# A change to a kernel

A Trainium2 kernel in raw Bass. Each change is traced through the code before it is run; then its result is given, and at the end why.

## The inputs

The reference program's inputs, by name, type and shape:

~~~text
x: float32 [2, 2048, 512]
ctx_1024: float32 [2, 77, 512]
L0_attn_Wz: float32 [4, 512, 128]
L0_attn_bz: float32 [4, 128]
L0_attn_Wh: float32 [4, 512, 128]
L0_attn_bh: float32 [4, 128]
L0_attn_Wg: float32 [512, 512]
L0_attn_bg: float32 [512]
L0_xattn_Wq: float32 [512, 512]
L0_xattn_bq: float32 [512]
L0_xattn_Wk: float32 [512, 512]
L0_xattn_bk: float32 [512]
L0_xattn_Wv: float32 [512, 512]
L0_xattn_bv: float32 [512]
L0_xattn_Wo: float32 [512, 512]
L0_xattn_bo: float32 [512]
L0_ffn_gate_W: float32 [512, 4]
L0_ffn_gate_b: float32 [4]
L0_ffn_W1: float32 [4, 512, 512]
L0_ffn_b1: float32 [4, 512]
L0_ffn_g1: float32 [4, 512]
L0_ffn_be1: float32 [4, 512]
L0_ffn_W2: float32 [4, 512, 512]
L0_ffn_b2: float32 [4, 512]
L0_ffn_g2: float32 [4, 512]
L0_ffn_be2: float32 [4, 512]
~~~

## The kernel

This version passes the check below. Parts that the changes do not touch are left out, as marked.

~~~python
from contextlib import ExitStack
import numpy as np
import concourse.bass as bass
from concourse import mybir
F32, F32R, I32 = mybir.dt.float32, mybir.dt.float32r, mybir.dt.int32
ACT = mybir.ActivationFunctionType
ALU = mybir.AluOpType
AX = mybir.AxisListType
P = 128
B, S, D = 2, 2048, 512
T = B * S
KC = D // P
CH = 512
TPC = CH // P
NCH = T // CH
NT = T // P
CPB = S // CH
NH, DH = 16, 32
HPG = P // DH
SK = 77
GK = HPG * SK
NE = 4
EPS = 1e-5
# ... lines 24 to 29 stand in the diff
PLANNED = max(EARLY, NSLOT - EARLY)
FRONT = 18
HI, LO = 0, 1
SQ = 32
ROUTE_CHOSEN, ROUTE_COUNTED, ROUTE_SHIFTED, ROUTE_WEIGHED, NROUTE = 7, 11, 13, 21, 28
TERMS = ((HI, HI), (HI, LO), (LO, HI))
ROW_BZ, ROW_BH, ROW_BG, ROW_BQ, ROW_BK, ROW_G1, ROW_BE1 = 0, 4, 8, 12, 16, 20, 36
NROWS = 52
TABW = NE * REG // P
def need(engine, semaphore, value):
    if isinstance(value, int) and value <= 0:
        return
    engine.wait_ge(semaphore, value)
def need_alone(engine, semaphore, value, passed):
    need(engine, semaphore, value)
    engine.sem_inc(passed, 1)
def decoder_layer(nc, io, out, scratch_kind="Internal"):
    ctx = ExitStack()
    with ctx:
        def sb(name, shape, dt):
            return ctx.enter_context(nc.sbuf_tensor(name, shape, dt))
        def sem(name):
            return ctx.enter_context(nc.semaphore(name))
        def sems(names):
            return [sem(n) for n in names.split()]
        def dram(name, shape, dt):
            return nc.dram_tensor(name, shape, dt, kind=scratch_kind).ap()
        x1_d = dram("x1_rows", [T, D], F32)
# ... lines 58 to 124 left out
        tile_slots = f_at(24, 2 * NSLOT).bitcast(I32).rearrange("p (i w) -> p i w", w=2)
# ... lines 126 to 130 left out
        before = sb("before", [P, P], F32)
# ... lines 132 to 156 left out
        kth = sb("kth_of", [P, 2, TPC, NE], F32)
        counts = sb("counts", [P, TPC + 1, NE], F32)
        pos = sb("positions", [P, TPC, NE], F32)
        kval = sb("kth_value", [P, 2, 2, TPC], F32)
        slot_ix = [sb(f"slot_rows{i}", [P, 2, TPC], I32) for i in range(2)]
        payload = [sb(f"slot_payload{i}", [P, TPC, 2, 2], I32) for i in range(2)]
        base_scale = sb("base_scale", [P, TPC], F32)
        base_shift = sb("base_shift", [P, TPC], F32)
        plan_e = sb("plan_experts", [P, NSLOT + 3], I32)
        plan_row = sb("plan_rows", [P, NSLOT], I32)
        plan_around = sb("plan_arounds", [P, (NSLOT + 1) // 2], I32)
        warm = sb("table_warm", [P, 1], F32)[:, :]
        tile_no = sb("tile_numbers", [P, PLANNED], F32)
        tile_ge = sb("tile_behind", [P, NE - 1, PLANNED], F32)
        tile_e = sb("tile_experts", [P, PLANNED], F32)
        tile_row = sb("tile_rows", [P, PLANNED], F32)
        tile_int = sb("tile_ints", [P, PLANNED], I32)
        total = sb("expert_totals", [P, NE], F32)
        total_i = sb("expert_total_ints", [P, NE], I32)
        tiles = sb("expert_tiles", [P, NE], F32)
        taken = sb("expert_tiles_taken", [P, NE], F32)
        first = sb("expert_first_tile", [P, NE], F32)
        jump = sb("expert_row_jump", [P, NE], F32)
        gix = [sb(f"gather_rows{i}", [P, 1], I32) for i in range(2)]
        six = [sb(f"scatter_rows{i}", [P, 1], I32) for i in range(2)]
        c_st = sb("moe_stats", [P, 2, 6], F32)
        c_mv = sb("moe_mean_var", [P, 2, 2], F32)
# ... lines 184 to 189 stand in the diff
        st1 = sb("ln1_stats", [P, TPC, 6], F32)
        mv1 = sb("ln1_mean_var", [P, TPC, 2], F32)
        ve1 = sb("ln1_var_eps", [P, TPC], F32)
        rs1 = sb("ln1_rstd", [P, TPC], F32)
        st2 = sb("ln2_stats", [P, TPC, 6], F32)
        mv2 = sb("ln2_mean_var", [P, TPC, 2], F32)
        mean2 = sb("ln2_mean", [P, NT], F32)
        ve2 = sb("ln2_var_eps", [P, NT], F32)
        rs2 = sb("ln2_rstd", [P, NT], F32)
        ps = ctx.enter_context(nc.psum_tensor("banks", [P, 8, CH], F32))
        mm_bank = [ps[:, i, :] for i in (2, 3)]
        s_banks = ps[:, 4:8, 0:GK]
        t_bank = [ps[:, i, :] for i in (0, 1)]
        z_bank = [ps[:, i, :] for i in (2, 3)]
        h_bank = [ps[:, i, :] for i in (4, 5)]
        g_bank = [ps[:, i, :] for i in (6, 7)]
        k_bank = z_bank + g_bank[::-1]
        cx_bank, m1_bank, m2_bank = ([ps[:, i, :] for i in pair] for pair in ((4, 5), (6, 3), (1, 7)))
        ch_bank, wb_bank, tail_bank = (ps[:, i, :] for i in (2, 0, 7))
        (const_ready, prow_in, ptr_done, pcol_ready, ctx_in, wk_in, wv_in, wz_in, wh_in, wg_in,
         w_hi, w_lo, ctxT_done, ctxT_hi, ctxT_lo, k_done, k_hi, k_lo, v_done, v_ready,
         zero_out, v_out, kzero, k_placed, pool_step, dve_passed, pool_passed) = sems(
            "const_ready prow_in ptr_done pcol_ready ctx_in wk_in wv_in wz_in wh_in wg_in "
            "w_hi w_lo ctxT_done ctxT_hi ctxT_lo k_done k_hi k_lo v_done v_ready "
            "zero_out v_out kzero k_placed pool_step dve_passed pool_passed")
        (x_in, ln1_stat, ln1_aggr, ln1_eps, ln1_rstd, xn_ready, a_t_done, xnT_hi, a_t_read, z_done,
         h_done, z_ready, b_ready, a_ready, h_ready, carry_ready, hT_hi, hT_lo, g_done, gate_ready, gh_ready,
         x1_out, ln2_stat, ln2_aggr, ln2_eps, ln2_rstd, split_hi, split_lo, split_out) = sems(
            "x_in ln1_stat ln1_aggr ln1_eps ln1_rstd xn_ready a_t_done xnT_hi a_t_read z_done "
            "h_done z_ready b_ready a_ready h_ready carry_ready hT_hi hT_lo g_done gate_ready gh_ready "
            "x1_out ln2_stat ln2_aggr ln2_eps ln2_rstd split_hi split_lo split_out")
        (consts_done, gw_in, bo_in, x1_in, v_in, mask_ready, x1n_ready, x1b_ready, b_t_done, x1T_hi, features_read,
         mm_done, mm_read, qT_hi, s_done, s_read, shift_ready, p_rec, p_ready, pT_by_act, pT_by_dve, outT_hi,
         ln3_stat, ln3_aggr, ln3_eps, ln3_rstd, xf_ready, base_scaled, base_ready, route, route_exp,
         scattered, scattered_aside, prefill_ready, prefill_out) = sems(
            "consts_done gw_in bo_in x1_in v_in mask_ready x1n_ready x1b_ready b_t_done x1T_hi features_read "
            "mm_done mm_read qT_hi s_done s_read shift_ready p_rec p_ready pT_by_act pT_by_dve outT_hi "
            "ln3_stat ln3_aggr ln3_eps ln3_rstd xf_ready base_scaled base_ready route route_exp "
# ... lines 228 to 237 stand in the diff
        gix_ready, six_ready, xf_filled = sems("gix_ready six_ready xf_filled")
        late_in, late_hi, late_lo = sems("late_in late_hi late_lo")
        gathered = [sem(f"gathered{i}") for i in range(2)]
        added = [sem(f"added{i}") for i in range(2)]
        split_in = [sem(f"split_in{i}") for i in range(2)]
        xf_out = [sem(f"xf_out{i}") for i in range(TPC)]
        base_out = [sem(f"base_out{i}") for i in range(2)]
        def t_group(c):
            return 0 if isinstance(c, int) and c == 0 else 8 * c - 4
        def tg_group(c):
            return 8 * (NCH - 1) + 4 if isinstance(c, int) and c == NCH - 1 else 8 * c + 8
        A_T_GROUPS = 8 * NCH
        T_ORDER = "p00 p01 p02 p03 x0 x1 x2 x3 p10 p11 p12 p13 p20 p21 p22 p23 p30 p31 p32 p33".split()
        MM_ORDER = "o0 o1 o2 r o3 v0 q0 v1 q1 q2 v2 q3 g v3".split()
        T_FIRST = T_ORDER
        MM_FIRST = "v0 q0 v1 q1 q2 v2 q3 v3".split()
        T_LAST = "p00 p01 p02 p03 p10 p11 p12 p13 p20 p21 p22 p23 xf0 xf1 p30 p31 p32 p33 xf2 xf3".split()
        MM_LAST = "o0 o1 r v0 o2 v1 o3 v2 v3 g".split()
        LEAD = {id(T_ORDER): "x0 x1 x2 x3".split(), id(MM_ORDER): "q0 q1 q2 q3".split()}
        FIRST = {id(T_ORDER): T_FIRST, id(MM_ORDER): MM_FIRST}
        LAST = {id(T_ORDER): T_LAST, id(MM_ORDER): MM_LAST}
        TAIL = {id(T_ORDER): "xf0 xf1 xf2 xf3".split(), id(MM_ORDER): "o0 o1 o2 o3 r".split()}
        def groups_of(order, c):
            if isinstance(c, int) and not 1 <= c < NCH - 1:
                named = LEAD if c < 0 else FIRST if c == 0 else LAST if c == NCH - 1 else TAIL
                return [(g, i % 2) for i, g in enumerate(named[id(order)])]
            n = c if isinstance(c, int) else 2
# ... lines 265 to 312 left out
        def tiles_of(engine, tile):
# ... lines 314 to 322 left out
            for i in range(FRONT):
                tile(i // 2, i % 2, lambda: by_tile(i), NSLOT - 1 - i)
            engine.wait_ge(plan_ready, 2)
            with engine.Fori(FRONT // 2, (NSLOT - 5) // 2) as n:
                held = []
                for u in range(2):
                    tile(n, u, lambda: by_pair(n, held, u), NSLOT)
            for i in range(NSLOT - 5, NSLOT):
                if i % 2 == 0:
                    held = []
                tile(i // 2, i % 2, lambda: by_pair(i // 2, held, i % 2), NSLOT - 1 - i)
# ... lines 334 to 337 left out
        def _(sp):
# ... lines 339 to 355 left out
            for hl in range(HPG):
                rows = slice(hl * DH, (hl + 1) * DH)
# ... lines 358 to 374 left out
            def load_late(c, first):
                need(sp, late_lo, c)
                src = io["L0_xattn_Wo" if first else "L0_xattn_Wq"].rearrange("(k p) f -> k p f", p=P)
                k = c if first else c - KC
                sp.dma_start(w_late, src[k] if isinstance(c, int) else src[bass.ds(k, 1)].rearrange(
                    "k p f -> p (k f)")).then_inc(late_in, 16)
            def a_chunk(c, first):
                for n in range(4):
                    if n == 1:
                        load_late(c, first)
# ... lines 385 to 444 left out
            def store_base(c, j, rows=None):
                t = 4 * c + j
                need(sp, base_ready, t + 1)
                sp.dma_start(out_v[t] if isinstance(t, int) else out_v[bass.ds(t, 1)].rearrange("n p f -> p (n f)"),
                             base[:, j % 2] if rows is None else rows).then_inc(base_out[j % 2], 16)
# ... lines 450 to 501 left out
            def load_slot_pairs(first, end):
                for n in range(first, end):
# ... lines 504 to 555 left out
            with sp.Fori(EARLY // 2, NSLOT // 2) as n:
                for u in range(2):
                    load_slots(n, u)
            load_slots(NSLOT // 2, 0)
            sp.wait_ge(added[0], 16 * ((NSLOT + 1) // 2))
            sp.wait_ge(added[1], 16 * (NSLOT // 2))
        @block.tensor
        def _(pe):
            def product(dst, terms, n_k, stationary, moving, part=None):
                last = None
                for t, (a, b) in enumerate(terms):
                    for k in range(n_k):
                        if part is not None and t * n_k + k not in part:
# ... lines 569 to 625 left out
            def t_free(c, name):
                before_c, group = group_before(c, name)
                if group is None:
# ... lines 629 to 933 left out
            def hidden_in(i, u):
                pe.wait_ge(n1_ready, i + 1)
                need(pe, hl_ready, i)
                for k in range(KC):
                    last = nc.tensor.transpose(ch_bank[:, k * P:(k + 1) * P], n1[u][:, k * P:(k + 1) * P], ident[:, :])
                last.then_inc(ch_done, 1)
            def second_product(i, u, e, between=None):
                pe.wait_ge(experts_ready, 2 * e + 2)
                pe.wait_ge(m2_filled, i + 1)
                pe.wait_ge(hh_ready, i + 1)
                expert_product(m2_bank[u], e, 1, hTc, (0, 1))
                pe.wait_ge(hl_ready, i + 1)
                if between is not None:
                    hidden_in(*between)
                expert_product(m2_bank[u], e, 1, hTc, (2,)).then_inc(m2_done, 1)
# ... lines 949 to 951 left out
            def c_tile(n, u, coming, after):
                i = 2 * n + u
                early = i if isinstance(i, int) else FRONT
                if after >= 2:
                    hidden_in(i, u)
                if after >= 3:
                    rows_in(n + 1 + u, 1 - u)
                if early == 0:
# ... lines 960 to 962 left out
                if early == 1:
                    pe.wait_ge(tail_pos_read, 1)
                    prime(m2_bank[1])
                experts = coming()
                if after >= 2:
                    first_product(i + 2, u, experts[4])
                second_product(i, u, experts[2], (i + 1, 1 - u) if 1 <= after < 3 else None)
                if early == 0:
# ... lines 971 to 991 left out
        def _(act):
# ... lines 993 to 1015 left out
            for m in range(KC):
                act.wait_ge(k_done, m + 1)
                nc.scalar.activation(kT[:, HI, :, m, :], k_bank[m][:, 0:B * SK].rearrange("p (b s) -> p b s", b=B),
                                     ACT.Identity, bias=pcol[:, ROW_BK + m:ROW_BK + m + 1]).then_inc(k_hi, 1)
# ... lines 1020 to 1032 left out
            def late_part(w, a, c, first):
                k = c if first else c - KC
                return w[:, a, k, :] if isinstance(c, int) else w[:, a, bass.ds(k, 1), :].rearrange("p k f -> p (k f)")
            def late_weight_hi(c, first):
                act.wait_ge(late_in, 16 * (c + 1))
                hi_part(late_part(wo if first else wq, HI, c, first), w_late, 1.0 if first else Q_SCALE).then_inc(late_hi, 1)
            def a_chunk(c, early, first=False, last=False):
                for m in range(KC):
# ... lines 1041 to 1045 left out
                    nc.scalar.activation(za[:, m % 2, :], z_bank[m % 2], ACT.Sigmoid,
                                         bias=pcol[:, ROW_BZ + m:ROW_BZ + m + 1]).then_inc(z_ready, 1)
                    if first and m == 2:
                        act.wait_ge(zero_out, 32)
                    if last and m == 2:
                        late_weight_hi(c, early)
                    if m == (2 if first else 1) or m == 3:
                        split_piece_hi(c, m // 2 if m == 3 else 0)
                h_hi(c, KC - 1)
                for m in range(KC):
# ... lines 1056 to 1062 left out
                    nc.scalar.activation(gate[:, m % 2, :], g_bank[m % 2], ACT.Sigmoid,
                                         bias=pcol[:, ROW_BG + m:ROW_BG + m + 1]).then_inc(gate_ready, 1)
                    if m == 2 or (m == 3 and not last):
                        split_piece_hi(c, m)
                if not last:
                    late_weight_hi(c, early)
            a_chunk(0, True, first=True)
# ... lines 1070 to 1074 left out
            def q_hi(c, m):
                act.wait_ge(mm_done, mm_num(c - 1, f"q{m}") + 1)
                nc.scalar.activation(qT[:, HI, m, :], mb(c - 1, f"q{m}"), ACT.Identity,
                                     bias=pcol[:, ROW_BQ + m:ROW_BQ + m + 1]).then_inc(qT_hi, 1)
            def exp_scores(c, m, tiles):
# ... lines 1080 to 1087 left out
                for j in tiles:
                    for hl in range(HPG):
                        keys, at = slice(hl * SK, (hl + 1) * SK), slice(HPG * j + hl, HPG * j + hl + 1)
                        nc.scalar.activation(pb[m % 2][:, j, keys], s_banks[:, j, keys], ACT.Exp,
                                             bias=nmax[:, m % 2, at], scale=-1.0,
# ... lines 1093 to 1108 left out
            def base_row(c, j):
                act.wait_ge(base_scaled, 2 * c + j // 2 + 1)
                need(act, base_out[j % 2], 16 * (2 * c + j // 2))
                nc.scalar.activation(base[:, j % 2, :], slot3(c)[:, j, :], ACT.Identity, scale=base_scale[:, j:j + 1],
                                     bias=base_shift[:, j:j + 1]).then_inc(base_ready, 1)
            def base_in_place(c, j):
                act.wait_ge(base_scaled, 2 * c + j // 2 + 1)
                act.wait_ge(xf_ready, 4 * c + j + 1)
                nc.scalar.activation(slot3(c)[:, j, :], slot3(c)[:, j, :], ACT.Identity, scale=base_scale[:, j:j + 1],
                                     bias=base_shift[:, j:j + 1]).then_inc(base_ready, 1)
# ... lines 1119 to 1227 left out
            act.wait_ge(g_done, KC * NCH)
            hi_part(ident_r, ident[:, :]).then_inc(mask_ready, 1)
            hi_part(mask_r.rearrange("p (h s) -> p h s", h=HPG),
                    causal[:, :].unsqueeze(1).to_broadcast([P, HPG, SK])).then_inc(mask_ready, 1)
            q_hi(0, 0)
            nc.scalar.activation(warm, ident[:, 0:1], ACT.Exp)
            split_piece_hi(NCH - 1, 3)
            q_hi(0, 1)
            for j in range(TPC):
                exp_scores(0, 0, (j,))
            q_hi(0, 2)
            exp_scores(0, 1, (0,))
            q_hi(0, 3)
            exp_scores(0, 1, (1,))
            first_turn()
            b_turn(1, back2=False)
            with act.Fori(2, NCH - 1) as c:
                b_turn(c)
            def row_of(rows, e):
                return rows[:, bass.ds(e, 1), :].rearrange("p e f -> p (e f)")
            def rows_hi(i, u):
                act.wait_ge(cx_done, i + 1)
                need(act, m1_done, i)
                hi_part(xT[:, HI].rearrange("p k t -> p (k t)"), cx_bank[u]).then_inc(cx_hi, 1)
            def fill_first(i, u, e):
                need(act, n1_ready, i - 1)
                nc.scalar.activation(m1_bank[u], row_of(b1_rows, e), ACT.Copy).then_inc(m1_filled, 1)
# ... lines 1255 to 1267 stand in the diff
            def weighed_be2(n, u, e):
                act.wait_ge(slots_in[u], 16 * (n + 1))
                need(act, y2_ready, 2 * n + u)
                nc.scalar.activation(wb_bank, row_of(be2_rows, e), ACT.Copy,
                                     scale=tile_slots[:, bass.ds(2 * n + u, 1), 1].bitcast(F32)).then_inc(wb_ready, 1)
            def hidden_norm(i, u):
                act.wait_ge(nm_ready, i + 1)
                need(act, ch_done, i - 1)
                nc.scalar.activation(n1[u], m1_bank[u], ACT.Identity, scale=c_rs[:, 0:1],
                                     bias=c_nm[:, 0:1]).then_inc(n1_ready, 1)
            def c_tile(n, u, coming, after):
                i = 2 * n + u
                early = i if isinstance(i, int) else FRONT
                experts = coming()
                if after >= 2:
                    fill_first(i + 2, u, experts[4])
                if early < 2:
                    hidden(i, experts[2])
# ... lines 1286 to 1292 stand in the diff
                        act.wait_ge(xf_out[j], 16 * NCH)
                    act.dma_start(be2_rows, io["L0_ffn_be2"].rearrange("e f -> (e f)").partition_broadcast(P).rearrange(
                        "p (e f) -> p e f", e=NE)).then_inc(be2_in, 16)
                if early == 1:
                    route_weights(NCH - 1)
                    act.wait_ge(be2_in, 16)
                if early >= 1:
                    weighed_be2(*((n, 0) if u else (n - 1, 1)), experts[1])
                if after >= 1:
                    hidden_norm(i + 1, 1 - u)
                if after >= 3:
                    rows_hi(i + 3, 1 - u)
                if 1 <= early < 3:
                    base_in_place(NCH - 1, early + 1)
            last_turn(NCH - 1)
            route_weights(NCH - 2)
            act.wait_ge(b1_in, 16)
            act.wait_ge(plan_ready, 1)
            act.wait_ge(primed, 1)
            fill_first(0, 0, expert_at(act, 0))
            for j in range(2, TPC):
                base_in_place(NCH - 2, j)
            for j in range(2):
                base_in_place(NCH - 1, j)
            rows_hi(1, 1)
            act.wait_ge(primed, 2)
            fill_first(1, 1, expert_at(act, 1))
            hidden_norm(0, 0)
            rows_hi(2, 0)
# ... lines 1322 to 1327 stand in the diff
            def lo_part(dst, src, hi):
                return V.tensor_tensor(dst, src, hi.bitcast(F32), ALU.subtract)
            V.memset(zeros_r[:, :].bitcast(F32), 0.0)
            V.memset(carry[:, :, :], 0.0).then_inc(kzero, 1)
            dve.wait_ge(ptr_done, 1)
            after_q = ROW_BQ + KC
            V.tensor_copy(pcol[:, 0:ROW_BQ], g_bank[0][:, 0:ROW_BQ])
            V.tensor_scalar(pcol[:, ROW_BQ:after_q], g_bank[0][:, ROW_BQ:after_q], Q_SCALE, None, ALU.mult)
            V.tensor_copy(pcol[:, after_q:], g_bank[0][:, after_q:NROWS]).then_inc(pcol_ready, 1)
            for half_k in range(2):
                dve.wait_ge(ctxT_hi, half_k + 1)
                lo_part(ctxT[:, LO, 2 * half_k:2 * half_k + 2, :],
                        t_bank[half_k][:, 0:2 * B * SK].rearrange("p (k n) -> p k n", k=2),
                        ctxT[:, HI, 2 * half_k:2 * half_k + 2, :]).then_inc(ctxT_lo, 1)
            def w_low(n, w, raw):
                dve.wait_ge(w_hi, n)
                lo_part(w[:, LO], raw, w[:, HI]).then_inc(w_lo, 1)
            w_low(1, wk, raw_wk)
            def xr(c, j):
                return ring[:, c % 3, j] if isinstance(c, int) else ring[:, bass.ds(c % 3, 1), j].rearrange(
                    "p r f -> p (r f)")
            def ln1_stats(c):
                need(dve, xn_ready, 4 * c)
                need_alone(dve, x_in, 16 * (c + 1), dve_passed)
                for j in range(TPC):
                    V.bn_stats(st1[:, j, :], xr(c, j)).then_inc(ln1_stat, 1)
                need_alone(dve, ln1_stat, 4 * (c + 1), dve_passed)
                for j in range(TPC):
# ... lines 1356 to 1358 left out
                V.tensor_scalar_add(ve1[:, :], mv1[:, :, 1], EPS).then_inc(ln1_eps, 1)
# ... lines 1360 to 1399 left out
            def ln2_means(c):
# ... lines 1401 to 1406 left out
                V.tensor_scalar_add(ve2[:, t], mv2[:, :, 1], EPS).then_inc(ln2_eps, 1)
# ... lines 1408 to 1426 left out
            def late_weight_lo(c, first):
                dve.wait_ge(late_hi, c + 1)
                k = c if first else c - KC
                hi, lo = ((wo if first else wq)[:, a, k, :] if isinstance(c, int) else
                          (wo if first else wq)[:, a, bass.ds(k, 1), :].rearrange("p k f -> p (k f)") for a in (HI, LO))
                V.scalar_tensor_tensor(lo, w_late, 1.0 if first else Q_SCALE, hi.bitcast(F32), ALU.mult,
                                       ALU.subtract).then_inc(late_lo, 1)
            def a_chunk(c, early, first=False, ahead=2):
                for m in range(KC):
                    if first and m == 1:
# ... lines 1437 to 1440 left out
                    if first and m == 1:
                        ln1_stats(1)
                    if m == (2 if first else 1):
                        split_piece_lo(c, 0)
                    if first and m == 2:
                        ln1_apply(1)
                    if m < 2 and not first:
                        x1_rows(c - 1, 2 * m)
                        x1_rows(c - 1, 2 * m + 1)
                    if m == 2 and not first:
                        ln2_means(c - 1)
                    if m == 2 and not ahead:
                        late_weight_lo(c, early)
# ... lines 1454 to 1466 left out
                for m in (2, 3):
                    if first and m == 2:
# ... lines 1469 to 1476 left out
                if ahead:
                    late_weight_lo(c, early)
# ... lines 1479 to 1498 left out
            for q in range(P // SQ):
                rows = slice(q * SQ, (q + 1) * SQ)
# ... lines 1501 to 1505 left out
            a_chunk(0, True, first=True)
# ... lines 1507 to 1516 left out
            def max_scores(c, m, i):
                n = 4 * c + m
                pair, heads = slice(2 * i, 2 * i + 2), slice(2 * HPG * i, 2 * HPG * (i + 1))
# ... lines 1520 to 1524 left out
            def invert_sums(c, m):
# ... lines 1526 to 1528 left out
                V.reciprocal(srec[:, m % 2, :], ssum[:, m % 2, :]).then_inc(p_rec, 1)
# ... lines 1530 to 1551 left out
            def ln3_pair(c, i):
# ... lines 1553 to 1557 left out
                V.tensor_scalar_add(ve3[:, 2 * i:2 * i + 2], mv3[:, 2 * i:2 * i + 2, 1], EPS).then_inc(ln3_eps, 1)
            def ln3_scales(c, i):
                dve.wait_ge(ln3_rstd, 2 * c + i + 1)
                pair = slice(2 * i, 2 * i + 2)
# ... lines 1562 to 1597 left out
            def choose(c, at, parts=range(2)):
                other = gs[:, :, :].unsqueeze(2).to_broadcast([P, TPC, NE, NE])
                own = gs[:, :, :].unsqueeze(3).to_broadcast([P, TPC, NE, NE])
                if 0 in parts:
                    if at is None:
# ... lines 1603 to 1632 left out
            def weigh(c, parts=range(3)):
# ... lines 1634 to 1637 left out
                if 1 in parts:
# ... lines 1639 to 1642 left out
                    step(V.reciprocal(grec[:, 1, :], grec[:, 0, :]))
# ... lines 1644 to 1651 left out
            def slots(c, at, name="r", aside=0, parts=range(3)):
                if 0 in parts:
                    if at is None:
# ... lines 1655 to 1686 left out
            def first_tiles(experts):
                for e in experts:
                    if e == 0:
                        plan_step(V.memset(first[:, 0:1], 0.0))
                    else:
                        plan_step(V.tensor_tensor(first[:, e:e + 1], first[:, e - 1:e], tiles[:, e - 1:e], ALU.add))
# ... lines 1693 to 1705 left out
            def plan_rows(count, e):
                number, rows = tile_no[:, 0:count], tile_row[:, 0:count]
                plan_step(V.tensor_scalar(tile_ge[:, e - 1, 0:count], number, first[:, e:e + 1], None, ALU.is_ge))
                plan_step(V.scalar_tensor_tensor(rows, tile_ge[:, e - 1, 0:count], jump[:, e - 1:e], rows,
                                                 ALU.mult, ALU.add))
            def plan_experts(at, count, part):
                experts, rows = tile_e[:, 0:count], tile_row[:, 0:count]
                if part == 0:
                    plan_step(V.tensor_tensor(experts, tile_ge[:, 0, 0:count], tile_ge[:, 1, 0:count], ALU.add))
                    plan_step(V.tensor_tensor(experts, experts, tile_ge[:, 2, 0:count], ALU.add))
                else:
                    plan_step(V.tensor_copy(plan_e[:, at:at + count], experts))
                    plan_step(V.tensor_copy(plan_row[:, at:at + count], rows))
            def plan_early(part):
# ... lines 1720 to 1731 left out
                if part == 3:
                    plan_step(V.tensor_scalar(taken[:, :], first[:, :], -1.0, float(EARLY), ALU.mult, ALU.add))
                    plan_step(V.tensor_scalar(taken[:, :], taken[:, :], 0.0, None, ALU.max))
                    plan_step(V.tensor_tensor(taken[:, :], taken[:, :], tiles[:, :], ALU.min))
            def plan_late(part):
                count = NSLOT - EARLY
# ... lines 1738 to 1752 left out
            def pack_plan(part):
                pairs = plan_around[:, 1:(NSLOT + 1) // 2]
                behind = NSLOT - 2
                if part == 0:
                    plan_step(V.memset(plan_e[:, NSLOT:], 0))
                    plan_step(V.tensor_copy(pairs, plan_e[:, 0:behind:2]))
                for k in ((1,), (2, 3), (4, 5))[part]:
                    plan_step(V.scalar_tensor_tensor(pairs, plan_e[:, k:behind + k:2], float(NE ** k), pairs,
# ... lines 1761 to 1945 left out
            ln2_means(NCH - 1)
            max_scores(0, 1, 0)
            invert_sums(0, 0)
            q_lo(0, 2)
            dve.wait_ge(gw_in, 16 * (2 + KC))
            first_turn()
            b_turn(1, back2=False)
            b_turn(2)
            with dve.Fori(3, EARLY_CH + 1) as c:
                b_turn(c)
            b_turn(EARLY_CH + 1, totals=True)
            b_turn(EARLY_CH + 2, planned=True)
            def row_of(rows, e):
                return rows[:, bass.ds(e, 1), :].rearrange("p e f -> p (e f)")
            def rows_lo(i, u):
                dve.wait_ge(cx_hi, i + 1)
                lo_part(xT[:, LO].rearrange("p k t -> p (k t)"), cx_bank[u],
                        xT[:, HI].rearrange("p k t -> p (k t)")).then_inc(cx_lo, 1)
            def statistics(i, which, src, ready, stat):
                need_alone(dve, ready, i + 1, dve_passed)
                V.bn_stats(c_st[:, which, :], src).then_inc(stat, 1)
            def moments(i, which, stat, aggr):
                need_alone(dve, stat, i + 1, dve_passed)
                V.bn_aggr(c_mv[:, which, :], c_st[:, which, :]).then_inc(aggr, 1)
            def add_eps(i, first, second):
                if first:
                    dve.wait_ge(c1_aggr, i + 2)
# ... lines 1973 to 1979 stand in the diff
                V.tensor_copy(gix[u][:, :], tile_slots[:, bass.ds(2 * n + u, 1), 0]).then_inc(gix_ready, 1)
            def norm_shift(i):
                dve.wait_ge(c_rstd, i + 1)
                V.scalar_tensor_tensor(c_nm[:, 0:1], c_mv[:, 0, 0:1], -1.0, c_rs[:, 0:1], ALU.mult,
                                       ALU.mult).then_inc(nm_ready, 1)
            def hidden_lo(i):
                dve.wait_ge(hh_ready, i + 1)
                lo_part(hTc[:, LO].rearrange("p k t -> p (k t)"), ch_bank,
                        hTc[:, HI].rearrange("p k t -> p (k t)")).then_inc(hl_ready, 1)
            def out_factor(n, u):
                i = 2 * n + u
                dve.wait_ge(c_rstd, i + 3 + (isinstance(i, int) and i >= NSLOT - 3))
                dve.wait_ge(slots_in[u], 16 * (n + 1))
# ... lines 1993 to 1998 stand in the diff
                i = 2 * n + u
                need(dve, added[u], 16 * n)
                dve.wait_ge(scale_ready, i + 1)
                V.tensor_copy(six[u][:, :], tile_slots[:, bass.ds(i, 1), 0]).then_inc(six_ready, 1)
                dve.wait_ge(v2_ready, i + 1)
                dve.wait_ge(wb_ready, i + 1)
                V.scalar_tensor_tensor(y2[u], v2, c_a[:, 0:1], wb_bank, ALU.mult, ALU.add).then_inc(y2_ready, 1)
            def c_tile(n, u, coming, after):
# ... lines 2007 to 2014 stand in the diff
                    dve.wait_ge(g2_in, 16)
                if early >= 1:
                    statistics(i - 1, 1, m2_bank[1 - u], m2_done, c2_stat)
# ... lines 2018 to 2029 stand in the diff
                    out_factor(*last)
                route_between(early)
                hidden_lo(i)
                if early == 0:
                    dve.wait_ge(tail_gate_done, 1)
                    biased_scores(NCH - 1, tail_bank).then_inc(tail_gate_read, 1)
                    choose(NCH - 1, None)
                    count(NCH - 1)
                if early >= 1:
                    out_rows(*last)
                if after >= 2:
                    statistics(i + 2, 0, m1_bank[u], m1_done, c1_stat)
                    moments(i + 2, 0, c1_stat, c1_aggr)
                if after >= 3:
                    rows_lo(i + 3, 1 - u)
                route_behind(early)
            def route_between(tile):
                if tile == 1:
                    weigh(NCH - 1, (0,))
                if tile == 2:
                    weigh(NCH - 1, (2,))
                if tile == 3:
                    slots(NCH - 1, None, aside=1, parts=(1,))
                if 4 <= tile < 10:
                    plan_late(2 * (tile - 4))
                if 10 <= tile < 12:
                    pack_plan(2 * (tile - 10))
# ... lines 2057 to 2073 left out
            weigh(last - 1)
            x2_rows(last, tail, 2)
            ln3_scales(last, 0)
            for j in range(2):
                ln3_apply(last, tail, j)
            x2_rows(last, tail, 3)
            ln3_pair(last, 1)
            read_positions(tail)
            gather_rows(2, 0)
            ln3_scales(last, 1)
            for j in range(2, TPC):
                ln3_apply(last, tail, j)
            rows_lo(1, 1)
            statistics(0, 0, m1_bank[0], m1_done, c1_stat)
            moments(0, 0, c1_stat, c1_aggr)
            add_eps(-1, True, False)
            for j in range(2):
                xf_features(last, tail, j)
            norm_shift(0)
            for j in range(2, TPC):
                xf_features(last, tail, j)
            statistics(1, 0, m1_bank[1], m1_done, c1_stat)
            moments(1, 0, c1_stat, c1_aggr)
            slots(last - 1, tail)
            rows_lo(2, 0)
            plan_early(3)
            tiles_of(dve, c_tile)
            i = NSLOT - 1
# ... lines 2102 to 2115 stand in the diff
            G.memset(tie[:, :, :], 0.0)
            for e in range(NE):
                G.memset(region0[:, e:e + 1], float(e * REG))
            G.iota(tok_i[:, :], pattern=[[SQ, TPC]], base=0, channel_multiplier=1)
            G.iota(tile_int[:, :], pattern=[[1, PLANNED]], base=0, channel_multiplier=0)
            G.iota(tab0[:, :, 0], pattern=[[1, TABW]], base=0, channel_multiplier=TABW)
            G.memset(ident[:, :], 0.0).then_inc(pool_step, 1)
            pool.wait_ge(pool_step, 1)
            G.affine_select(out=ident[:, :], in_=ident[:, :], compare_op=ALU.not_equal, fill=1.0, base=0,
                            pattern=[[-1, P]], channel_multiplier=1).then_inc(const_ready, 1)
            G.memset(kblk[:, :, :, :, :].rearrange("p a b m g -> p (a b m g)").bitcast(F32), 0.0).then_inc(pool_step, 1)
            for e in range(1, NE):
                G.memset(tie[:, e, 0:e], 1.0)
            G.affine_select(out=causal[:, :], in_=causal[:, :], compare_op=ALU.is_ge, fill=MASKED, base=0,
                            pattern=[[-1, SK]], channel_multiplier=1)
            G.affine_select(out=before[:, :], in_=before[:, :], compare_op=ALU.is_gt, fill=0.0, base=0,
                            pattern=[[1, P]], channel_multiplier=-1).then_inc(consts_done, 1)
            def ln1_pow(c):
                pool.wait_ge(ln1_eps, c + 1)
                need(pool, xn_ready, 4 * c)
                G.tensor_tensor(rs1[:, :], ve1[:, :], half[:, 0:TPC], ALU.pow).then_inc(ln1_rstd, 1)
            def ln2_pow(c):
                t = bass.ds(4 * c, 4)
                pool.wait_ge(ln2_eps, c + 1)
                G.tensor_tensor(rs2[:, t], ve2[:, t], half[:, 0:TPC], ALU.pow).then_inc(ln2_rstd, 1)
            ln1_pow(0)
            pool.wait_ge(kzero, 1)
            pool.wait_ge(w_hi, 4)
            G.dma_start(xf_d[T:T + P, :], zeros_r[:, 0:D].bitcast(F32)).then_inc(zero_out, 16)
            G.dma_start(out[T:T + P, :], zeros_r[:, 0:D].bitcast(F32)).then_inc(zero_out, 16)
# ... lines 2146 to 2153 left out
            def add_bo(c, js):
                for j in js:
                    need_alone(pool, x1n_ready, 4 * c + j + 1, pool_passed)
                    G.tensor_tensor(slot3(c)[:, j, :], slot3(c)[:, j, :], bo_rows, ALU.add).then_inc(x1b_ready, 1)
            def normalise(c, m):
                pool.wait_ge(p_rec, 4 * c + m + 1)
                p3 = pb[m % 2].rearrange("p j (h s) -> p (j h) s", h=HPG)
                G.tensor_tensor(p3, p3, srec[:, m % 2, :].unsqueeze(2).to_broadcast([P, TPC * HPG, SK]),
                                ALU.mult).then_inc(p_ready, 1)
            def ln3_pow(c, i):
                pool.wait_ge(ln3_eps, 2 * c + i + 1)
                need(pool, xf_ready, 4 * (c - 1) + 2 * i + 2)
                pair = slice(2 * i, 2 * i + 2)
                G.tensor_tensor(rs3[:, pair], ve3[:, pair], half[:, 0:2], ALU.pow).then_inc(ln3_rstd, 1)
            def scatter(c, j, aside=0, ks=range(2)):
                need_alone(pool, route, NROUTE * (c + 1), pool_passed)
                for k in ks:
                    G.indirect_dma_start(slots_d, bass.IndirectOffsetOnAxis(slot_ix[aside][:, k, j:j + 1], 0),
# ... lines 2172 to 2211 left out
                scatter(c - 3, 3)
            def gather(n, u):
                i = 2 * n + u
                need(pool, cx_done, i - 1)
                need(pool, gathered[u], 16 * n)
                need_alone(pool, gix_ready, i + 1, pool_passed)
                G.indirect_dma_start(xg[u], None, xf_d, bass.IndirectOffsetOnAxis(gix[u][:, 0:1], 0)).then_inc(
                    gathered[u], 16)
            def widen_gate(wide, narrow):
                G.memset(wide[:, :, NE:SQ], 0.0)
                G.tensor_copy(wide[:, :, 0:NE], narrow[:, :, :]).then_inc(pool_step, 1)
            pool.wait_ge(prefill_out, 16)
            pool.wait_ge(gw_in, 16 * (2 + KC))
            pool.wait_ge(g_done, KC * NCH)
            widen_gate(wide_gate_p, gate_wp)
            b_turn(0, back=False, back3=False)
            b_turn(1, back3=False)
            b_turn(2, back3=False)
            with pool.Fori(3, NCH - 1) as c:
                b_turn(c)
            for j in range(TPC):
                pool.wait_ge(xf_out[j], 16 * EARLY_CH)
            last_turn(NCH - 1)
            def add_out(n, u):
                i = 2 * n + u
                need(pool, added[1 - u], 16 * (n + u))
                need(pool, y2_ready, i + 1)
                need_alone(pool, six_ready, i + 1, pool_passed)
# ... lines 2240 to 2246 stand in the diff
                G.tensor_tensor(c_rs[:, which], c_ve[:, which], half[:, which], ALU.pow).then_inc(c_rstd, 1)
            def c_tile(n, u, coming, after):
                i = 2 * n + u
# ... lines 2250 to 2260 stand in the diff
                    scatter(last - 1, early // 2, ks=(early % 2,))
                elif early < 16:
                    scatter(last, (early - 8) // 2, aside=1, ks=(early % 2,))
                if early >= 1:
                    add_out(*((n, 0) if u else (n - 1, 1)))
            last = NCH - 1
            gather(1, 0)
            for j in range(2):
                scatter(last - 2, j, aside=1)
            ln3_pow(last, 0)
            for j in range(2, TPC):
                scatter(last - 2, j, aside=1)
            gather(1, 1)
            ln3_pow(last, 1)
            rstd(-1, True, False)
            for i in range(2):
# ... lines 2277 to 2283 stand in the diff
    from concourse.bass_utils import run_bass_kernel_spmd
    nc = bacc.Bacc("TRN2", target_bir_lowering=False, num_devices=1)
    arrays = {f"in_{name}": np.ascontiguousarray(array) for name, array in inputs.items()}
    io = {name: nc.dram_tensor(f"in_{name}", arrays[f"in_{name}"].shape, mybir.dt.from_np(arrays[f"in_{name}"].dtype),
                               kind="ExternalInput").ap() for name in inputs}
    out = nc.dram_tensor("out", [T + P, D], F32, kind="ExternalOutput").ap()
    decoder_layer(nc, io, out)
    result = run_bass_kernel_spmd(nc, [arrays], core_ids=[0]).results[0]["out"]
    return result[:T].reshape(B, S, D)
~~~

## The check

Each version is built for the chip and then run in the instruction-level simulator with its race detector on. The run must end, and the outputs must be finite and agree with the reference within bounds. A version can fail by a data race, a semaphore race, a deadlock, NaN or inf, wrong values, a read of memory that it has not written, or a refusal by the build. The simulator fills memory that was never written with NaN and refuses most reads of bytes that still belong to an earlier tile.

## Change 1, to the kernel above

~~~diff
--- before.py
+++ after.py
@@ -24,6 +24,7 @@
 MASKED = 2.0 ** 99
 Q_SCALE = -float(DH) ** -0.5
 NSLOT = 2 * T // P + NE - 1
+ROOTS_FROM = 2
 REG = (T // P + NE + 2) * P
 EARLY_CH = NCH - 4
 EARLY = 2 * EARLY_CH * TPC - (NE - 1)
@@ -184,6 +185,7 @@
         c_ve = sb("moe_var_eps", [P, 2], F32)
         c_rs = sb("moe_rstd", [P, 2], F32)
         c_nm = sb("moe_shift", [P, 1], F32)
+        eps = sb("eps", [P, 1], F32)
         c_a = sb("moe_scale", [P, 1], F32)
         pcol = sb("param_cols", [P, NROWS], F32)
         carry = sb("carry", [P, KC, NCH + B + 1], F32)
@@ -228,10 +230,10 @@
             "scattered scattered_aside prefill_ready prefill_out")
         xf_back, xf_turned = sems("xf_back xf_turned")
         (b1_in, b2_in, g2_in, be2_in, tail_gate_done, tail_gate_read, tail_pos_done, tail_pos_read, plan, plan_ready, experts_ready, cx_done, cx_hi, cx_lo, primed, m1_filled, m1_done,
-         ch_done, relu_done, hh_ready, hl_ready, m2_filled, m2_done, c1_stat, c1_aggr, c2_stat, c2_aggr, c_eps, c_rstd,
+         ch_done, relu_done, hh_ready, hl_ready, m2_filled, m2_done, c1_stat, c1_aggr, c2_stat, c2_aggr, c_dev, c_rstd,
          nm_ready, n1_ready, scale_ready, v2_ready, wb_ready, y2_ready) = sems(
             "b1_in b2_in g2_in be2_in tail_gate_done tail_gate_read tail_pos_done tail_pos_read plan plan_ready experts_ready cx_done cx_hi cx_lo primed m1_filled m1_done "
-            "ch_done relu_done hh_ready hl_ready m2_filled m2_done c1_stat c1_aggr c2_stat c2_aggr c_eps c_rstd "
+            "ch_done relu_done hh_ready hl_ready m2_filled m2_done c1_stat c1_aggr c2_stat c2_aggr c_dev c_rstd "
             "nm_ready n1_ready scale_ready v2_ready wb_ready y2_ready")
         w_in = [sem(f"w_in{i}") for i in range(2 * NE)]
         slots_in = [sem(f"slots_in{i}") for i in range(2)]
@@ -1255,13 +1257,25 @@
             def fill_second(i, u, e):
                 need(act, v2_ready, i - 1)
                 nc.scalar.activation(m2_bank[u], row_of(b2_rows, e), ACT.Copy).then_inc(m2_filled, 1)
-            def hidden(i, e):
+            def deviations(i, first, second):
+                if first:
+                    act.wait_ge(c1_aggr, i + 2)
+                if second:
+                    act.wait_ge(c2_aggr, i)
+                act.wait_ge(c_rstd, i + 1)
+                which = slice(0 if first else 1, 2 if second else 1)
+                nc.scalar.activation(c_ve[:, which], c_mv[:, which, 1], ACT.Sqrt, bias=eps[:, 0:1]).then_inc(c_dev, 1)
+            def hidden(i, e, after=None):
+                if after == 1:
+                    deviations(i, True, False)
                 act.wait_ge(ch_done, i + 1)
                 for k in range(KC):
                     at = slice(k * P, (k + 1) * P)
                     nc.scalar.activation(ch_bank[:, at], ch_bank[:, at], ACT.Relu,
                                          scale=pcol[:, bass.ds(e * KC + (ROW_G1 + k), 1)],
                                          bias=pcol[:, bass.ds(e * KC + (ROW_BE1 + k), 1)]).then_inc(relu_done, 1)
+                if after is not None:
+                    deviations(i + (after < 2), after >= 2, True)
                 need(act, m2_done, i)
                 act.wait_ge(relu_done, KC * (i + 1))
                 hi_part(hTc[:, HI].rearrange("p k t -> p (k t)"), ch_bank).then_inc(hh_ready, 1)
@@ -1286,7 +1300,7 @@
                     act.wait_ge(primed, 3 + early)
                 fill_second(i, u, experts[2])
                 if early >= 2:
-                    hidden(i, experts[2])
+                    hidden(i, experts[2], after)
                 if early == 0:
                     act.wait_ge(b_t_done, t_num(NCH, "xf3") + 1)
                     for j in range(TPC):
@@ -1322,6 +1336,7 @@
             act.wait_ge(b2_in, 16)
             tiles_of(act, c_tile)
             weighed_be2((NSLOT - 1) // 2, (NSLOT - 1) % 2, expert_at(act, NSLOT - 1))
+            deviations(NSLOT + 1, False, True)
         @block.vector
         def _(dve):
             V = nc.vector
@@ -1973,7 +1988,13 @@
                 if second:
                     dve.wait_ge(c2_aggr, i)
                 which = slice(0 if first else 1, 2 if second else 1)
-                V.tensor_scalar_add(c_ve[:, which], c_mv[:, which, 1], EPS).then_inc(c_eps, 1)
+                V.tensor_scalar_add(c_ve[:, which], c_mv[:, which, 1], EPS).then_inc(c_dev, 1)
+            def inverse(i, first, second):
+                dve.wait_ge(c_dev, i + 2)
+                if first:
+                    need(dve, n1_ready, i + 1)
+                which = slice(0 if first else 1, 2 if second else 1)
+                V.reciprocal(c_rs[:, which], c_ve[:, which]).then_inc(c_rstd, 1)
             def gather_rows(n, u):
                 need(dve, gathered[u], 16 * n)
                 dve.wait_ge(slots_in[u], 16 * (n + 1))
@@ -1993,6 +2014,7 @@
                 V.tensor_tensor(c_a[:, 0:1], c_rs[:, 1:2], tile_slots[:, bass.ds(i, 1), 1].bitcast(F32),
                                 ALU.mult).then_inc(scale_ready, 1)
             def out_shift(n, u, e):
+                dve.wait_ge(c2_aggr, 2 * n + u + 1)
                 V.scalar_tensor_tensor(v2, m2_bank[u], c_mv[:, 1, 0:1], row_of(g2_rows, e), ALU.subtract,
                                        ALU.mult).then_inc(v2_ready, 1)
             def out_rows(n, u):
@@ -2007,8 +2029,6 @@
                 i = 2 * n + u
                 last = (n, 0) if u else (n - 1, 1)
                 early = i if isinstance(i, int) else FRONT
-                if after == 1:
-                    add_eps(i, True, False)
                 if early == 1:
                     dve.wait_ge(tail_pos_done, 1)
                     shifted_positions(tail_bank, True).then_inc(tail_pos_read, 1)
@@ -2018,12 +2038,16 @@
                     expert = coming()[1]
                     moments(i - 1, 1, c2_stat, c2_aggr)
                 if after == 1:
+                    inverse(i, True, False)
                     norm_shift(i + 1)
-                add_eps(i, after >= 2, early >= 1)
+                if early < ROOTS_FROM:
+                    add_eps(i, after >= 2, early >= 1)
                 if after >= 5:
                     gather_rows(n + 2 + u, 1 - u)
                 if early >= 1:
                     out_shift(*last, expert)
+                if early >= ROOTS_FROM:
+                    inverse(i + (after < 2), after >= 2, True)
                 if after >= 2:
                     norm_shift(i + 1)
                 if early >= 1:
@@ -2102,14 +2126,15 @@
             expert = expert_at(dve, i)
             statistics(i, 1, m2_bank[i % 2], m2_done, c2_stat)
             moments(i, 1, c2_stat, c2_aggr)
-            add_eps(i + 1, False, True)
             out_shift(i // 2, i % 2, expert)
+            inverse(NSLOT + 1, False, True)
             out_factor(i // 2, i % 2)
             out_rows(i // 2, i % 2)
         @block.gpsimd
         def _(pool):
             G = nc.gpsimd
             G.memset(half[:, :], -0.5)
+            G.memset(eps[:, :], EPS)
             G.memset(causal[:, :], 0.0)
             G.memset(before[:, :], 1.0)
             G.memset(ones[:, :], 1.0)
@@ -2240,7 +2265,7 @@
                 G.indirect_dma_start(out, bass.IndirectOffsetOnAxis(six[u][:, 0:1], 0), y2[u], None,
                                      compute_op=ALU.add).then_inc(added[u], 16)
             def rstd(i, first, second):
-                pool.wait_ge(c_eps, i + 2)
+                pool.wait_ge(c_dev, i + 2)
                 if first:
                     need(pool, n1_ready, i + 1)
                 which = slice(0 if first else 1, 2 if second else 1)
@@ -2250,11 +2275,8 @@
                 early = i if isinstance(i, int) else FRONT
                 if early == 0:
                     gather(2, 0)
-                if after == 1:
-                    rstd(i, True, False)
-                    rstd(i + 1, False, True)
-                else:
-                    rstd(i + (after < 1), after >= 2, early >= 1)
+                if early < ROOTS_FROM:
+                    rstd(i, True, early >= 1)
                 if after >= 5:
                     gather(n + 2 + u, 1 - u)
                 if early < 8:
@@ -2277,7 +2299,6 @@
                 pool.wait_ge(base_out[i], 16 * EARLY_CH * TPC // 2)
             pool.wait_ge(zero_out, 32)
             tiles_of(pool, c_tile)
-            rstd(NSLOT + 1, False, True)
             add_out((NSLOT - 1) // 2, (NSLOT - 1) % 2)
 def kernel(**inputs):
     import concourse.bacc as bacc
~~~

### Trace

Step 1. The hunks in order.
- `ROOTS_FROM = 2` is a new constant.
- `eps` is a new [P,1] F32 SBUF tensor.
- The semaphore `c_eps` is renamed `c_dev`.
- ACT gains `deviations`, which reads `c_mv` and `eps`, writes `c_ve` and raises `c_dev`. `hidden` gains `after`.
- ACT's `c_tile` passes `after` to `hidden` from tile 2 on.
- ACT's tail gains `deviations(NSLOT + 1, False, True)`.
- DVE's `add_eps` raises `c_dev`. The new `inverse` reads `c_ve`, writes `c_rs` and raises `c_rstd`.
- `out_shift` gains a wait on `c2_aggr`.
- DVE's `c_tile` drops the early `add_eps` for after == 1, keeps `add_eps` for tiles 0 and 1 and uses `inverse` elsewhere. Its tail swaps `add_eps(i + 1, ...)` for `inverse(NSLOT + 1, ...)`.
- Pool gains `G.memset(eps...)`. `rstd` waits on `c_dev` and is called only for -1, 0 and 1. The tail `rstd` is gone.

Step 2. Tile numbers. T = 4096, so NSLOT = 2*32 + 3 = 67. FRONT tiles 0..17 get after = 66 - i. The loop runs n = 9..30, tiles 18..61, with after = 67. Tiles 62..66 get after = 4, 3, 2, 1, 0.

Step 3. Before the change, `c_eps` counts were -1 → 1, tile 0 → 2, tile i → i+2 up to tile 64 → 66. Tile 65 gave two (67, 68), tile 66 gave 69 and the tail 70. The removed Pool calls waited `i + 2` with arguments 65, 66, 67, 68, that is 67..70. Here the argument of `rstd` ran ahead of that of `add_eps`: the old second call in tile 65 was `add_eps(65, False, True)` beside `rstd(66, False, True)`. The difference matters later.

Step 4. Head, tiles 0 and 1. DVE `add_eps(-1)`, `(0)` and `(1)` bring `c_dev` to 3. Pool `rstd(-1)`, `(0)` and `(1)` wait for 1, 2, 3 and bring `c_rstd` to 3. ACT calls `hidden(i, experts[2])` there with after None, so no deviation is issued. No double count.

Step 5. Tile 2, the handover. ACT `deviations(2, True, True)` waits `c1_aggr` 4, `c2_aggr` 2, `c_rstd` 3. Do these arrive before DVE blocks? DVE tile 1 runs `moments(3, 0, ...)`, giving `c1_aggr` 4. DVE tile 2 runs `moments(1, 1, ...)`, giving `c2_aggr` 2, ahead of its `inverse(2)`. `c_rstd` 3 is from Pool. ACT raises `c_dev` to 4, which `inverse(2)` awaits. It also waits `n1_ready` 3, which ACT's `hidden_norm(2)` in tile 1 gives. Does overwriting `c_ve` race with Pool's read in `rstd(1)`? `act.wait_ge(c_rstd, i + 1)` with 3 orders it after.

Step 6. A middle tile i = 30. `deviations(30)` waits `c1_aggr` 32 (DVE tile 29, `moments(31)`), `c2_aggr` 30 (DVE tile 30, `moments(29, 1)`), `c_rstd` 31. It gives `c_dev` 32, and `inverse(30)` waits 32. `norm_shift(31)` then waits `c_rstd` 32, and `hidden_norm(31)` follows. Is `c_mv` overwritten while ACT reads it? `moments(32, 0)` comes after `inverse(30)` on DVE, which has waited for that ACT read to finish. `out_shift(29)` waits `c2_aggr` 30, which replaces the ordering that `add_eps` gave on the engine. `out_factor(29)` waits `c_rstd` 32, already reached. This closes; each wait is met by work issued earlier on its own or the other queue.

Step 7. `c_rs[:, 1]` in `inverse(30)` against the previous `out_factor` read: that read raised `scale_ready`, and `out_rows` in tile 29 waited for it with `dve.wait_ge(scale_ready, i + 1)`. `c_rs[:, 0]` is read by ACT's `hidden_norm(30)`, guarded by `n1_ready` 31, and by DVE's `norm_shift(30)`, whose `nm_ready` that norm waited for. Closed.

Step 8. Operands. ACT reads [P,2] or [P,1] SBUF and a [P,1] F32 bias, computing func(scale*in + bias), so sqrt(var + eps) is formed; the reciprocal is VectorE's, as the Trainium skill's ScalarE page advises. `c_ve` and `c_rs` are F32 SBUF. `eps` is written at Pool's start; first read is in tile 2, after `c_rstd` 3, which Pool's `rstd(1)` raises far behind that memset on the same queue.

Step 9. Tile 64, after = 2. `deviations(64, True, True)` waits `c1_aggr` 66, `c2_aggr` 64, `c_rstd` 65; all are reachable. `c_dev` becomes 66 and `c_rstd` 66. DVE's `moments(66, 0)` gives `c1_aggr` 67.

Step 10. Tile 65, after = 1. ACT first runs `deviations(65, True, False)`: `c1_aggr` 67 and `c_rstd` 66 are met, `c_dev` = 67. DVE runs `moments(64, 1)`, giving `c2_aggr` 65, then `inverse(65, True, False)` waits `c_dev` 67 and `n1_ready` 66, both met; `c_rstd` = 67. `norm_shift(66)` passes. `out_shift` for tile 64 waits `c2_aggr` 65, met. Then `inverse(i + (after < 2), after >= 2, True)` is `inverse(66, False, True)`, which waits `c_dev` 68.

Step 11. Who raises `c_dev` to 68? ACT, after the relus: `deviations(i + (after < 2), after >= 2, True)` is `deviations(66, False, True)`. Its `act.wait_ge(c2_aggr, i)` asks for 66. Is it available? `c2_aggr` is raised once per `moments(i - 1, 1, ...)`, so tile 65 leaves it at 65. The 66th increment is `moments(65, 1)` in DVE tile 66, behind the blocked `inverse(66)` on the same queue. That moment also needs `m2_done` 66, whose product needs `hh_ready` 66, which stands behind the blocked ACT wait. So DVE waits for ACT and ACT for DVE. The shift of argument is right for `c_dev` and `c_rstd` but one too high for `c2_aggr`.

Step 12. Could an unseen line raise `c2_aggr` once more? The printed `moments` waits `stat, i + 1` with the same index, and tile 1's `add_eps` waits `c2_aggr` 1 after `moments(0, 1)`, so the count matches the printed calls. The tail confirms it: `deviations(NSLOT + 1, False, True)` asks for `c2_aggr` 68, while the printed increments are tiles 1..66 plus one in the tail, 67 in all. Tile 66 likewise asks for 67 when only 66 is due.

Step 13. Weighing. Tiles 0 to 64 show no race or stale read in the printed lines. The stop at tile 65 holds on every schedule, because the needed increment is behind the waiting instruction. The forecast is a deadlock between ACT's `deviations(66, False, True)` and DVE's `inverse(66, False, True)`.

Verdict before the run: it deadlocks (chance of passing: 3 in 100).

### Result

The version deadlocked.

~~~text
DeadlockException: Deadlock detected!
simulate(): machine quiescent with 6 timeline(s) still parked — deadlock:
  Core 0: DVE waits for ACT, ACT waits for DVE.
  The program has branches, so an instruction said to be still to come may never run.
  Core 0: DVE is stuck at I-17016 (Reciprocal, kernel.py:1997): c_dev (Sem220) is 67 and must be >= 68. ACT I-12544 (Activation, kernel.py:1267) would add 1, but comes 1 instruction after I-12543, where ACT is stuck; 2 more instructions would add to it.
  Core 0: ACT is stuck at I-12543 (EventSemaphore, just before kernel.py:1267): c2_aggr (Sem219) is 65 and must be >= 66. DVE I-17042 (BNStatsAggregate, kernel.py:1984) would add 1, but comes 14 instructions after I-17016, where DVE is stuck; 1 more instruction would add to it.
  Core 0: PL is stuck at I-17949 (EventSemaphore, just before kernel.py:2265): y2_ready (Sem227) is 64 and must be >= 65. DVE I-17027 (TensorScalarPtr, kernel.py:2027) would add 1, but comes 7 instructions after I-17016, where DVE is stuck; 2 more instructions would add to it.
  Core 0: PE is stuck at I-18538 (FusedRegOps, just before kernel.py:917): hh_ready (Sem212) is 65 and must be >= 66. ACT I-12547 (Activation, kernel.py:996) would add 1, but comes 3 instructions after I-12543, where ACT is stuck; 1 more instruction would add to it.
  Core 0: SP is stuck at I-1217 (EventSemaphore, just after kernel.py:502): added0 (Sem246) is 512 and must be >= 544. PL I-17952 (DMACopy, kernel.py:2265) would add 16, but comes 2 instructions after I-17949, where PL is stuck; 1 more instruction would add to it.
~~~

## Trying a fix

Step 11 found it: the shifted argument suits `c_dev` and `c_rstd` but asks `c2_aggr` for one too many, so ACT waits for 66 at 65 while DVE's `Reciprocal` waits for `c_dev` 68. Step 12's two later calls repeat it; one conditional count in `deviations` mends all three.

~~~diff
--- before.py
+++ after.py
@@ -1262,5 +1262,5 @@
                     act.wait_ge(c1_aggr, i + 2)
                 if second:
-                    act.wait_ge(c2_aggr, i)
+                    act.wait_ge(c2_aggr, i if first else i - 1)
                 act.wait_ge(c_rstd, i + 1)
                 which = slice(0 if first else 1, 2 if second else 1)
~~~

Calls with arguments 66, 67 and 68 now ask for `c2_aggr` 65, 66 and 67, each raised before the matching `inverse`. Then `c_dev` and `c_rstd` both reach 70, as `out_factor` in the tail requires. Calls with both flags keep their count. Each next `moments` still follows the `inverse` that awaits ACT's read, so no early overwrite appears. The remaining risk is a fault in the unexecuted last tiles, or in left-out lines. Chance of passing: 90 in 100.

The patched version passed the check.

The run confirms the conditional count: the check ends and passes, though the patched version was not run on a chip. The patch cures the fault. ACT's reads of `c_mv` still follow the `moments` that write it, overwrites of `c_ve` and `c_mv` stay ordered by `c_rstd` and `c_dev`, and nothing of the change is given up. The forecast's "as `out_factor` in the tail requires" fits `c_rstd` only; the 70 of `c_dev` is what `inverse(NSLOT + 1, False, True)` awaits.

## Why change 1 failed

An increment that stands behind a wait depending on it never comes; the code and the message give this rule. Before the change, `add_eps(i, ...)` waited for `c2_aggr` with the tile's own index, on the queue that raises it. The shifted index was that of Pool's `rstd`, which waited with it for `c_eps` and not for `c2_aggr`. The Trainium skill's page on debugging hangs names unsatisfiable semaphore waits as a cause of hangs, so a chip would hang too (not run).

The trace in hindsight. Step 11 decided it, with the exact values of the message. Step 12's doubt about an unseen increment of `c2_aggr` is settled by the count that the message shows. The excess waits that step 12 lists for tile 66 and the tail were not reached in the failing run; the patched version has neither, since it asks for 66 and 67 there. The closures in steps 5 to 9 rest on printed lines and agree with the run reaching tile 65; the patched version keeps those orderings.

To carry over. When one index feeds waits on several semaphores and some iterations shift it, recount each semaphore separately. Here one call was issued twice in tile 65, which puts `c_dev` and `c_rstd` up by two in that tile, while `c2_aggr` goes up by one.
